# A change to a kernel

A Trainium2 kernel in raw Bass. Each change is traced through the code before it is run; then its result is given, and at the end why.

## The inputs

The reference program's inputs, by name, type and shape:

~~~text
x: float32 [12500, 64]
src: int32 [200000]
dst: int32 [200000]
edge_attr_2: float32 [200000, 2]
edge_type_8: int32 [200000]
L0_gnn_W1: float32 [9, 64, 64]
L0_gnn_root1: float32 [64, 64]
L0_gnn_b1: float32 [64]
L0_gnn_W2: float32 [9, 64, 64]
L0_gnn_root2: float32 [64, 64]
L0_gnn_b2: float32 [64]
L1_gnn_W1: float32 [8, 64, 64]
L1_gnn_root1: float32 [64, 64]
L1_gnn_b1: float32 [64]
L1_gnn_W2: float32 [8, 64, 64]
L1_gnn_root2: float32 [64, 64]
L1_gnn_b2: float32 [64]
~~~

## The kernel

This version passes the check below. Lines that stand in the diff are not repeated here, as marked.

~~~python
from contextlib import ExitStack
import concourse.bass as bass
from concourse import mybir
FP32 = mybir.dt.float32
INT32 = mybir.dt.int32
ALU = mybir.AluOpType
ACT = mybir.ActivationFunctionType
AX = mybir.AxisListType
NODES, EDGES, D = 12500, 200000, 64
P = 128
WINDOW = 128
ROWS = -(-NODES // P)
NODES_UP = ROWS * P
GROUP = 14
CHUNK = 2
CHUNKS = GROUP // CHUNK
GROUPS = -(-EDGES // (P * GROUP))
PAIRS = GROUPS // 2
TILES = GROUPS * GROUP
ACC_ROWS = NODES_UP + WINDOW
SPLINE_K, RELATIONS = 9, 8
LAYER_K = [SPLINE_K, SPLINE_K, RELATIONS, RELATIONS]
# ... lines 23 to 33 stand in the diff
    with ctx:
        def sb(name, shape, dt=FP32):
# ... lines 36 to 51 stand in the diff
        A_sb = sb("A_sb", [P, SPLINE_K * D])
# ... lines 53 to 66 stand in the diff
        bias_sb = [sb(f"bias{l}", [P, D]) for l in range(LAYERS)]
        ident = sb("ident", [P, P])
        node_i = sb("node_i", [P, WINDOW], INT32)
        node = sb("node", [P, WINDOW])
        eps = sb("eps", [P, 1])
        zeros = sb("zeros", [P, D])
        least = sb("least", [P, 2, GROUPS])
        ends = sb("ends", [GROUPS, 2])
        ends_wide = sb("ends_wide", [GROUPS, 2, P])
        ends_i = sb("ends_i", [1, 2, GROUPS], INT32)
        span = sb("span", [1, GROUPS])
        tab = sb("tab", [1, GROUPS, 2], INT32)
        mean = sb("mean", [P, ROWS])
        var = sb("var", [P, ROWS])
        std = sb("std", [P, ROWS])
# ... lines 82 to 89 stand in the diff
        s_const = sem("s_const")
# ... lines 91 to 103 stand in the diff
        s_init = sem("s_init")
        s_acc_init = sem("s_acc_init")
        s_tab_min = sem("s_tab_min")
        s_tab_T = sem("s_tab_T")
        s_tab_ends = sem("s_tab_ends")
        s_tab_wide = sem("s_tab_wide")
        s_tab = sem("s_tab")
# ... lines 111 to 118 stand in the diff
        s_AT_sb = sem("s_AT_sb")
        s_O = sem("s_O")
        s_sum = sem("s_sum")
        s_acc_load = sem("s_acc_load")
        s_acc_store = sem("s_acc_store")
        s_out = sem("s_out")
        block = ctx.enter_context(nc.Block())
        def node_view(dram, a, b):
            return dram[0:NODES_UP, :].rearrange("(p r) f -> p r f", r=ROWS)[:, a:b, :]
        def counter(eng, name):
            reg = eng.alloc_register(name)
            eng.reg_mov(reg, 0)
# ... lines 131 to 155 stand in the diff
                    start = eng.value_load(tab[0:1, bass.ds(g, 1), 0:1].rearrange("p a b -> p (a b)"),
                                           min_val=0, max_val=NODES)
                    count = eng.value_load(tab[0:1, bass.ds(g, 1), 1:2].rearrange("p a b -> p (a b)"),
                                           min_val=1, max_val=MAX_PASSES)
                    eng.reg_mov(first_row, start)
# ... lines 161 to 185 stand in the diff
            eng.wait_ge(s_pool, 1)
# ... lines 187 to 195 stand in the diff
                        eng.wait_ge(s_index, group + 1)
# ... lines 197 to 203 stand in the diff
        def _(eng):
            eng.wait_ge(s_root_zero, 1)
            for l in range(LAYERS):
                full, rest = divmod(LAYER_K[l] * D, P)
                eng.dma_start(root_sb[l][0:D, 0:D], roots[l]).then_inc(s_weights, 16)
                eng.dma_start(root_sb[l][D:P, D:2 * D], roots[l]).then_inc(s_weights, 16)
                eng.dma_start(bias_sb[l][:, :], biases[l].rearrange("(a f) -> a f", a=1).to_broadcast([P, D]))\
                   .then_inc(s_weights, 16)
                eng.dma_start(W_sb[l][:, 0:full, :],
                              weights[l][0:full * P, :].rearrange("(c p) f -> p c f", p=P)).then_inc(s_weights, 16)
# ... lines 214 to 280 stand in the diff
        @block.tensor
        def _(eng):
# ... lines 283 to 290 stand in the diff
                for t in range(n):
                    r = b * BATCH + 2 * t
                    last = eng.transpose(AT[:, b % 2, t * P:(t + 1) * P],
                                         h[:, r:r + 2, :].rearrange("p r f -> p (r f)"), ident[:, :])
                last.then_inc(s_hT, 1)
            def root_batch(l, b):
                eng.wait_ge(s_hT_sb, l * BATCHES + b + 1)
                if b >= 2:
                    eng.wait_ge(s_init, l * BATCHES + b - 1)
                n = min(BATCH, ROWS - b * BATCH) // 2
                for t in range(n):
                    last = eng.matmul(O[:, b % 2, t * 2 * D:(t + 1) * 2 * D], hT_sb[:, b % 2, t * P:(t + 1) * P],
                                      root_sb[l][:, :], start=True, stop=True)
                last.then_inc(s_root, 1)
            def group_tables():
                eng.wait_ge(s_tab_min, 1)
                for i in range(2):
                    last = eng.transpose(AT[0:GROUPS, 0, i * P:(i + 1) * P], least[:, i, :], ident[:, :])
                last.then_inc(s_tab_T, 1)
                eng.wait_ge(s_tab_ends, 1)
                for i in range(2):
                    last = eng.matmul(O[:, 0, i * P:i * P + GROUPS], ends_wide[:, i, :], ident[0:GROUPS, 0:GROUPS],
                                      start=True, stop=True)
# ... lines 314 to 321 stand in the diff
                    last = eng.transpose(AT[0:rest, 1, 0:P], A_sb[:, full * P:full * P + rest], ident[:, :])
# ... lines 323 to 330 stand in the diff
                if rest:
                    last = eng.matmul(O[:, 0, 0:D], AT_sb[0:rest, full, :], W_sb[l][0:rest, full, :],
                                      start=False, stop=True)
                last.then_inc(s_O, 1)
            passes = counter(eng, "tensor_passes")
            for l in range(LAYERS):
                if l == 0:
                    group_tables()
# ... lines 339 to 373 stand in the diff
        @block.vector
        def _(eng):
            steps = [0]
            def step(ins):
                steps[0] += 1
                ins.then_inc(s_v, 1)
            def settled():
                eng.wait_ge(s_v, steps[0])
            for l in range(LAYERS):
                step(eng.memset(root_sb[l][:, :], 0.0))
# ... lines 384 to 399 stand in the diff
                    step(eng.tensor_scalar(mean[:, a:b], mean[:, a:b], 1.0 / D, None, MUL))
# ... lines 401 to 418 stand in the diff
                settled()
                by_group = rel[:, :].rearrange("p (g t) -> p g t", t=GROUP)
                step(eng.tensor_reduce(least[:, 0, :], by_group, AX.X, ALU.min))
                eng.tensor_reduce(least[:, 1, :], by_group, AX.X, MAX).then_inc(s_tab_min, 1)
                eng.wait_ge(s_tab_T, 1)
                step(eng.tensor_reduce(ends[:, 0:1], AT[0:GROUPS, 0, 0:P], AX.X, ALU.min))
                step(eng.tensor_reduce(ends[:, 1:2], AT[0:GROUPS, 0, P:2 * P], AX.X, MAX))
                settled()
                eng.tensor_copy(ends_wide[:, :, :], ends[:, :].unsqueeze(2).to_broadcast([GROUPS, 2, P]))\
                   .then_inc(s_tab_ends, 1)
                eng.wait_ge(s_tab_wide, 1)
                step(eng.tensor_tensor(by_group, by_group,
                                       O[:, 0, 0:GROUPS].unsqueeze(2).to_broadcast([P, GROUPS, GROUP]), SUB))
                step(eng.tensor_copy(ends_i[0:1, :, :],
                                     O[0:1, 0, 0:2 * P].rearrange("p (a g) -> p a g", a=2)[:, :, 0:GROUPS]))
                settled()
                step(eng.tensor_tensor(ends_i[0:1, 1, :], ends_i[0:1, 1, :], ends_i[0:1, 0, :], SUB))
                step(eng.tensor_copy(tab[0:1, :, 0], ends_i[0:1, 0, :]))
                settled()
                step(eng.tensor_scalar(ends_i[0:1, 1, :], ends_i[0:1, 1, :], WINDOW.bit_length() - 1, None,
                                       ALU.arith_shift_right))
                settled()
# ... lines 441 to 497 stand in the diff
                    eng.tensor_tensor(acc_init[:, r0:r1, :],
# ... lines 499 to 508 stand in the diff
                        count = eng.value_load(tab[0:1, bass.ds(g, 1), 1:2].rearrange("p a b -> p (a b)"),
# ... lines 510 to 520 stand in the diff
                                eng.tensor_tensor(S[:, t0:t1, :],
                                                  node[:, :].unsqueeze(1).to_broadcast([P, CHUNK, WINDOW]),
# ... lines 523 to 545 stand in the diff
def kernel(**inputs):
    import numpy as np
    import concourse.bacc as bacc
    from concourse.bass_utils import run_bass_kernel_spmd
    def by_tile(a, fill):
        a = np.asarray(a)
        up = np.full((TILES * P,) + a.shape[1:], fill, a.dtype)
        up[:EDGES] = a
        up = up.reshape((GROUPS, P, GROUP) + a.shape[1:])
        return np.ascontiguousarray(np.moveaxis(up, 1, 0)).reshape((P, TILES) + a.shape[1:])
    x = np.zeros((NODES_UP, D), np.asarray(inputs["x"]).dtype)
    x[:NODES] = inputs["x"]
    arrays = {
        "x": x,
        "src": by_tile(inputs["src"], 0),
        "dst": by_tile(inputs["dst"], NODES),
        "attr": np.ascontiguousarray(np.moveaxis(by_tile(inputs["edge_attr_2"], 0), 2, 1)),
        "etype": by_tile(inputs["edge_type_8"], 0),
    }
    for part in ("L0", "L1"):
        for n in ("1", "2"):
            w = np.asarray(inputs[f"{part}_gnn_W{n}"])
            arrays[f"W_{part}_{n}"] = np.ascontiguousarray(w.reshape(-1, D))
            arrays[f"root_{part}_{n}"] = np.ascontiguousarray(inputs[f"{part}_gnn_root{n}"])
            arrays[f"b_{part}_{n}"] = np.ascontiguousarray(inputs[f"{part}_gnn_b{n}"])
    nc = bacc.Bacc("TRN2", target_bir_lowering=False, num_devices=1)
    aps = {name: nc.dram_tensor(name, a.shape, mybir.dt.from_np(a.dtype), kind="ExternalInput").ap()
           for name, a in arrays.items()}
    out = nc.dram_tensor("out", (NODES_UP, D), FP32, kind="ExternalOutput").ap()
    layers = [f"{part}_{n}" for part in ("L0", "L1") for n in ("1", "2")]
    gnn_kernel(nc, aps["x"], aps["src"], aps["dst"], aps["attr"], aps["etype"],
               [aps["W_" + s] for s in layers], [aps["root_" + s] for s in layers],
               [aps["b_" + s] for s in layers], out)
    got = run_bass_kernel_spmd(nc, [arrays], core_ids=[0])
    return got.results[0]["out"][:NODES]
~~~

## The check

Each version is built for the chip and then run in the instruction-level simulator with its race detector on. The run must end, and the outputs must be finite and agree with the reference within bounds. A version can fail by a data race, a semaphore race, a deadlock, NaN or inf, wrong values, a read of memory that it has not written, or a refusal by the build. The simulator fills memory that was never written with NaN and refuses most reads of bytes that still belong to an earlier tile.

## Change 1, to the kernel above

~~~diff
--- before.py
+++ after.py
@@ -23,11 +23,14 @@
 LAYERS = len(LAYER_K)
 LAST_N = 1 << 17
 MAX_PASSES = -(-(NODES + 1) // WINDOW)
-HALVES = [(0, 48), (48, ROWS)]
+PARTS = [(0, 24), (24, 48), (48, 72), (72, ROWS)]
+LONGEST = max(b - a for a, b in PARTS)
 BATCH = 8
 BATCHES = -(-ROWS // BATCH)
 EPS = 1e-5
 MUL, ADD, SUB, MAX = ALU.mult, ALU.add, ALU.subtract, ALU.max
+BANK = 512
+SPLITS = {SPLINE_K: 2, RELATIONS: 1}
 assert GROUPS % 2 == 0 and GROUP % CHUNK == 0
 def gnn_kernel(nc, x, src, dst, attr, etype, weights, roots, biases, out):
     ctx = ExitStack()
@@ -36,16 +39,17 @@
             return ctx.enter_context(nc.sbuf_tensor(name, shape, dt))
         def sem(name):
             return ctx.enter_context(nc.semaphore(name))
-        table = [nc.dram_tensor(f"table{l}", (NODES_UP, D), FP32, kind="Internal").ap() for l in range(LAYERS)]
+        table = {l: nc.dram_tensor(f"table{l}", (NODES_UP, D), FP32, kind="Internal").ap() for l in (0, 2)}
         acc = [nc.dram_tensor(f"acc{l}", (ACC_ROWS, D), FP32, kind="Internal").ap() for l in range(LAYERS)]
         xres = sb("xres", [P, ROWS, D])
         h = sb("h", [P, ROWS, D])
-        coef = sb("coef", [P, TILES, SPLINE_K])
+        basis = sb("basis", [P, 2, TILES, 3])
         rel = sb("rel", [P, TILES])
         srcs = sb("srcs", [P, TILES + 2 * GROUP], INT32)
-        etypes = sb("etypes", [P, TILES], INT32)
+        relation = sb("relation", [P, TILES])
         rows = sb("rows", [P, 2, GROUP, D])
         index = sb("index", [P, 2, GROUP], INT32)
+        coef = sb("coef", [P, GROUP, SPLINE_K])
         relq = sb("relq", [P, GROUP])
         S = sb("S", [P, GROUP, WINDOW])
         M = sb("M", [P, GROUP, SPLINE_K * D])
@@ -53,14 +57,12 @@
         AT_sb = sb("AT_sb", [P, 5, P])
         acc_in = sb("acc_in", [P, D])
         acc_sum = sb("acc_sum", [P, D])
+        acc_init = sb("acc_init", [P, ROWS, D])
         flat = M[:, :, :].rearrange("p t n -> p (t n)")
         attr_sb = flat[:, 0:2 * TILES].rearrange("p (a t) -> p a t", a=2)
-        dst_sb = flat[:, 2 * TILES:3 * TILES].bitcast(INT32)
-        squares = flat[:, 3 * TILES:3 * TILES + (ROWS - 48) * D]
-        S_flat = S[:, :, :].rearrange("p t n -> p (t n)")
-        basis = [[attr_sb[:, 0, :], flat[:, 2 * TILES:3 * TILES], flat[:, 3 * TILES:4 * TILES]],
-                 [attr_sb[:, 1, :], S_flat[:, 0:TILES], flat[:, 4 * TILES:5 * TILES]]]
-        acc_init = flat[:, 0:ROWS * D].rearrange("p (r f) -> p r f", f=D)
+        etype_sb = flat[:, 2 * TILES:3 * TILES].bitcast(INT32)
+        squares = [flat[:, 3 * TILES + i * LONGEST * D:3 * TILES + (i + 1) * LONGEST * D] for i in range(2)]
+        dst_sb = acc_init[:, :, :].rearrange("p r f -> p (r f)")[:, 0:TILES].bitcast(INT32)
         hT_sb = sb("hT_sb", [P, 2, 4 * P])
         W_sb = [sb(f"W{l}", [P, 5, D]) for l in range(LAYERS)]
         root_sb = [sb(f"root{l}", [P, 2 * D]) for l in range(LAYERS)]
@@ -82,8 +84,8 @@
         A = ctx.enter_context(nc.psum_tensor("A", [P, 2, 1024], FP32))
         AT = ctx.enter_context(nc.psum_tensor("AT", [P, 2, 512], FP32))
         O = ctx.enter_context(nc.psum_tensor("O", [P, 2, 512], FP32))
-        s_x = [sem(f"s_x{i}") for i in range(2)]
-        s_acc_back = [sem(f"s_acc_back{i}") for i in range(2)]
+        s_x = [sem(f"s_x{i}") for i in range(len(PARTS))]
+        s_acc_back = [sem(f"s_acc_back{i}") for i in range(len(PARTS))]
         s_edges = [sem(f"s_edges_{n}") for n in ("src", "dst", "attr", "type")]
         s_weights = sem("s_weights")
         s_root_zero = sem("s_root_zero")
@@ -91,13 +93,14 @@
         s_pool = sem("s_pool")
         s_node = sem("s_node")
         s_v = sem("s_v")
+        s_basis = sem("s_basis")
         s_centred = sem("s_centred")
         s_squares = sem("s_squares")
-        s_squares_used = sem("s_squares_used")
         s_var = sem("s_var")
         s_std = sem("s_std")
         s_h = sem("s_h")
         s_table = sem("s_table")
+        s_finished = sem("s_finished")
         s_hT = sem("s_hT")
         s_hT_sb = sem("s_hT_sb")
         s_root = sem("s_root")
@@ -111,8 +114,8 @@
         s_index = sem("s_index")
         s_gathered = [[sem(f"s_gathered{a}_{c}") for c in range(CHUNKS)] for a in range(2)]
         s_rel = sem("s_rel")
+        s_coef = sem("s_coef")
         s_vec_chunk = sem("s_vec_chunk")
-        s_act_chunk = sem("s_act_chunk")
         s_chunk_free = sem("s_chunk_free")
         s_A_sb = sem("s_A_sb")
         s_AT = sem("s_AT")
@@ -131,25 +134,28 @@
             return reg
         @block.sync
         def _(eng):
-            for i, (a, b) in enumerate(HALVES):
+            eng.dma_start(dst_sb, dst).then_inc(s_edges[1], 16)
+            for i, (a, b) in enumerate(PARTS):
                 eng.dma_start(xres[:, a:b, :], node_view(x, a, b)).then_inc(s_x[i], 16)
+                if i == 0:
+                    eng.dma_start(attr_sb, attr).then_inc(s_edges[2], 16)
+            eng.dma_start(etype_sb, etype).then_inc(s_edges[3], 16)
             eng.dma_start(srcs[:, 0:TILES], src).then_inc(s_edges[0], 16)
             eng.dma_start(srcs[:, TILES:], src[:, 0:2 * GROUP]).then_inc(s_edges[0], 16)
-            eng.dma_start(dst_sb, dst).then_inc(s_edges[1], 16)
-            eng.dma_start(attr_sb, attr).then_inc(s_edges[2], 16)
-            eng.dma_start(etypes[:, :], etype).then_inc(s_edges[3], 16)
+            eng.dma_start(acc_in[:, :], x[0:P, :]).then_inc(s_acc_load, 16)
             passes = counter(eng, "sync_passes")
             first_row = counter(eng, "sync_first_row")
             stores = counter(eng, "sync_stores")
             sums = counter(eng, "sync_sums")
             for l in range(LAYERS):
-                for i, (a, b) in enumerate(HALVES):
-                    eng.wait_ge(s_h, 2 * l + i + 1)
-                    eng.dma_start(node_view(table[l], a, b), h[:, a:b, :]).then_inc(s_table, 16)
+                if l in table:
+                    for i, (a, b) in enumerate(PARTS):
+                        eng.wait_ge(s_h, len(PARTS) * (l // 2) + i + 1)
+                        eng.dma_start(node_view(table[l], a, b), h[:, a:b, :]).then_inc(s_table, 16)
                 eng.wait_ge(s_init, BATCHES * (l + 1))
-                eng.dma_start(node_view(acc[l], 0, ROWS), acc_init).then_inc(s_acc_init, 16)
-                eng.dma_start(acc[l][NODES_UP:ACC_ROWS, :], zeros[:, :]).then_inc(s_acc_init, 16)
-                eng.wait_ge(s_acc_init, 32 * (l + 1))
+                eng.dma_start(node_view(acc[l], 0, ROWS), acc_init[:, :, :]).then_inc(s_acc_init, 16)
+                eng.dma_start(acc[l][NODES_UP:ACC_ROWS, :], zeros[:, :]).then_inc(s_acc_store, 16)
+                eng.wait_ge(s_acc_init, 16 * (l + 1))
                 if l == 0:
                     eng.wait_ge(s_tab, 1)
                 with eng.Fori(0, GROUPS) as g:
@@ -161,25 +167,27 @@
                     with eng.Fori(0, count):
                         n = eng.snap(passes, min_val=0, max_val=LAST_N)
                         window = acc[l][bass.ds(eng.snap(first_row, min_val=0, max_val=NODES), WINDOW), :]
-                        eng.reg_mov(stores, n * 16)
-                        eng.reg_mov(sums, n + (l + 1))
+                        eng.reg_mov(stores, n * 16 + 16 * (l + 1))
+                        eng.reg_mov(sums, n + (l + 2))
                         eng.wait_ge(s_acc_store, stores)
                         eng.wait_ge(s_sum, sums)
                         eng.dma_start(acc_in[:, :], window).then_inc(s_acc_load, 16)
-                        eng.wait_ge(s_sum, n + (l + 2))
+                        eng.wait_ge(s_sum, n + (l + 3))
                         eng.dma_start(window, acc_sum[:, :]).then_inc(s_acc_store, 16)
                         eng.reg_add(passes, passes, 1)
                         eng.reg_add(first_row, first_row, WINDOW)
-                stored = eng.snap(eng.snap(passes, min_val=0, max_val=LAST_N) * 16)
-                eng.wait_ge(s_acc_store, stored)
-                eng.wait_ge(s_table, 32 * (l + 1))
+                n = eng.snap(passes, min_val=0, max_val=LAST_N)
+                eng.reg_mov(stores, n * 16 + 16 * (l + 1))
+                eng.wait_ge(s_acc_store, stores)
+                eng.sem_inc(s_finished, 1)
+                eng.wait_ge(s_table, 16 * len(PARTS) * (l // 2 + 1))
                 eng.wait_ge(s_root, BATCHES * (l + 1))
-                for i, (a, b) in enumerate(HALVES):
+                for i, (a, b) in enumerate(PARTS):
                     eng.dma_start(h[:, a:b, :], node_view(acc[l], a, b)).then_inc(s_acc_back[i], 16)
-            for i, (a, b) in enumerate(HALVES):
-                eng.wait_ge(s_h, 2 * LAYERS + i + 1)
+            for i, (a, b) in enumerate(PARTS):
+                eng.wait_ge(s_h, 2 * len(PARTS) + i + 1)
                 eng.dma_start(node_view(out, a, b), h[:, a:b, :]).then_inc(s_out, 16)
-            eng.wait_ge(s_out, 32)
+            eng.wait_ge(s_out, 16 * len(PARTS))
         @block.gpsimd
         def _(eng):
             eng.memset(ident[:, :], 0.0).then_inc(s_pool, 1)
@@ -187,9 +195,28 @@
             eng.affine_select(out=ident[:, :], in_=ident[:, :], compare_op=ALU.not_equal, fill=1.0,
                               base=0, pattern=[[-1, P]], channel_multiplier=1).then_inc(s_const, 1)
             eng.iota(node_i[:, :], pattern=[[1, WINDOW]], base=0, channel_multiplier=0).then_inc(s_const, 1)
+            b0, b1, b2 = (basis[:, :, :, i] for i in range(3))
+            eng.wait_ge(s_edges[2], 16)
+            eng.tensor_scalar(b0, attr_sb, 0.5, None, MUL).then_inc(s_pool, 1)
+            eng.tensor_tensor(b1, attr_sb, attr_sb, MUL).then_inc(s_pool, 1)
+            eng.wait_ge(s_pool, 3)
+            eng.tensor_tensor(b2, b0, attr_sb, MUL).then_inc(s_pool, 1)
+            eng.tensor_tensor(b1, attr_sb, b1, SUB).then_inc(s_pool, 1)
+            eng.wait_ge(s_pool, 5)
+            eng.tensor_tensor(b0, b2, attr_sb, SUB).then_inc(s_pool, 1)
+            eng.tensor_scalar(b1, b1, 0.5, None, ADD).then_inc(s_basis, 1)
+            eng.wait_ge(s_pool, 6)
+            eng.tensor_scalar(b0, b0, 0.5, None, ADD).then_inc(s_basis, 1)
+            eng.wait_ge(s_edges[3], 16)
+            eng.tensor_copy(relation[:, :], etype_sb).then_inc(s_basis, 1)
             groups = counter(eng, "gpsimd_groups")
             for l in range(LAYERS):
-                eng.wait_ge(s_table, 32 * (l + 1))
+                if l in table:
+                    source = table[l]
+                    eng.wait_ge(s_table, 16 * len(PARTS) * (l // 2 + 1))
+                else:
+                    source = acc[l - 1]
+                    eng.wait_ge(s_finished, l)
                 with eng.Fori(0, PAIRS):
                     for side in range(2):
                         group = eng.snap(groups, min_val=0, max_val=LAYERS * GROUPS)
@@ -197,7 +224,7 @@
                         eng.reg_add(groups, groups, 1)
                         for t in range(GROUP):
                             eng.indirect_dma_start(
-                                rows[:, side, t, :], None, table[l],
+                                rows[:, side, t, :], None, source,
                                 bass.IndirectOffsetOnAxis(ap=index[:, side, t:t + 1], axis=0),
                             ).then_inc(s_gathered[side][t // CHUNK], 16)
         @block.scalar
@@ -214,67 +241,57 @@
                 if rest:
                     eng.dma_start(W_sb[l][0:rest, full, :], weights[l][full * P:, :]).then_inc(s_weights, 16)
             def norm(done):
-                for i, (a, b) in enumerate(HALVES):
-                    eng.wait_ge(s_centred, 2 * done + i + 1)
-                    if i or done:
-                        eng.wait_ge(s_squares_used, 2 * done + i)
-                    eng.activation(squares[:, 0:(b - a) * D], h[:, a:b, :].rearrange("p r f -> p (r f)"),
+                for i, (a, b) in enumerate(PARTS):
+                    count = len(PARTS) * done + i
+                    eng.wait_ge(s_centred, count + 1)
+                    if count >= 2:
+                        eng.wait_ge(s_var, count - 1)
+                    eng.activation(squares[i % 2][:, 0:(b - a) * D], h[:, a:b, :].rearrange("p r f -> p (r f)"),
                                    ACT.Square).then_inc(s_squares, 1)
-                for i, (a, b) in enumerate(HALVES):
-                    eng.wait_ge(s_var, 2 * done + i + 1)
+                for i, (a, b) in enumerate(PARTS):
+                    eng.wait_ge(s_var, len(PARTS) * done + i + 1)
                     eng.activation(std[:, a:b], var[:, a:b], ACT.Sqrt, bias=eps[:, 0:1], scale=1.0 / D)\
                        .then_inc(s_std, 1)
             def evacuate_A(l, n):
                 eng.wait_ge(s_chunk_free, n * CHUNKS + CHUNKS)
-                eng.wait_ge(s_AT, n + l)
-                eng.activation(A_sb[:, 0:LAYER_K[l] * D].unsqueeze(1),
-                               A[:, bass.ds((n + 1) % 2, 1), 0:LAYER_K[l] * D], ACT.Copy).then_inc(s_A_sb, 1)
+                eng.wait_ge(s_AT, n + (l + 1))
+                banks, width = SPLITS[LAYER_K[l]], LAYER_K[l] * D
+                eng.activation(A_sb[:, 0:width].rearrange("p (b n) -> p b n", b=banks),
+                               A[:, bass.ds((n + 1) % 2, 1), 0:banks * BANK]
+                               .rearrange("p a (b n) -> p (a b) n", b=banks)[:, :, 0:width // banks],
+                               ACT.Copy).then_inc(s_A_sb, 1)
             def evacuate_AT(l, n):
                 full, rest = divmod(LAYER_K[l] * D, P)
-                eng.wait_ge(s_AT, n + (l + 1))
-                eng.wait_ge(s_O, n + l)
+                eng.wait_ge(s_AT, n + (l + 2))
+                eng.wait_ge(s_O, n + (l + 1))
                 last = eng.activation(AT_sb[:, 0:full, :].rearrange("p c n -> p (c n)"),
                                       AT[:, 0, 0:full * P], ACT.Copy)
                 if rest:
                     last = eng.activation(AT_sb[0:rest, full, :], AT[0:rest, 1, 0:P], ACT.Copy)
                 last.then_inc(s_AT_sb, 1)
             eng.wait_ge(s_node, 1)
+            eng.sem_inc(s_A_sb, 1)
+            eng.sem_inc(s_AT_sb, 1)
             passes = counter(eng, "scalar_passes")
             for l in range(LAYERS):
-                if l in (0, 2):
+                if l in table:
                     norm(l // 2)
                 for b in range(BATCHES):
                     eng.wait_ge(s_hT, l * BATCHES + b + 1)
                     if b >= 2:
                         eng.wait_ge(s_root, l * BATCHES + b - 1)
                     w = min(BATCH, ROWS - b * BATCH) * D
-                    eng.activation(hT_sb[:, b % 2, 0:w], AT[:, b % 2, 0:w], ACT.Copy).then_inc(s_hT_sb, 1)
+                    eng.activation(hT_sb[:, b % 2, 0:w], AT[:, b % 2, 0:w], ACT.Relu).then_inc(s_hT_sb, 1)
                 if l == 0:
                     eng.wait_ge(s_tab, 1)
-                if l in (0, 2):
-                    eng.wait_ge(s_tab, 2 + l // 2)
-                eng.wait_ge(s_acc_init, 32 * (l + 1))
-                k = LAYER_K[l] - 1
-                with eng.Fori(0, PAIRS) as pair:
-                    for side in range(2):
-                        g = eng.snap(pair * 2 + side, min_val=0, max_val=GROUPS - 1)
-                        count = eng.value_load(tab[0:1, bass.ds(g, 1), 1:2].rearrange("p a b -> p (a b)"),
-                                               min_val=1, max_val=MAX_PASSES)
-                        tile0 = eng.snap(g * GROUP, min_val=0, max_val=TILES - GROUP)
-                        with eng.Fori(0, count):
-                            n = eng.snap(passes, min_val=0, max_val=LAST_N)
-                            for c in range(CHUNKS):
-                                eng.wait_ge(s_gathered[side][c], pair * (16 * CHUNK) + 16 * CHUNK * (l * PAIRS + 1))
-                                eng.wait_ge(s_chunk_free, n * CHUNKS + (c + 1))
-                                for t in range(c * CHUNK, (c + 1) * CHUNK):
-                                    eng.activation(M[:, t, k * D:(k + 1) * D], rows[:, side, t, :], ACT.Copy,
-                                                   scale=coef[:, bass.ds(tile0 + t, 1), k:k + 1]
-                                                   .rearrange("p a b -> p (a b)")).then_inc(s_act_chunk, 1)
-                                if c == 1:
-                                    evacuate_A(l, n)
-                                if c == 3:
-                                    evacuate_AT(l, n)
-                            eng.reg_add(passes, passes, 1)
+                with eng.Fori(0, GROUPS) as g:
+                    count = eng.value_load(tab[0:1, bass.ds(g, 1), 1:2].rearrange("p a b -> p (a b)"),
+                                           min_val=1, max_val=MAX_PASSES)
+                    with eng.Fori(0, count):
+                        n = eng.snap(passes, min_val=0, max_val=LAST_N)
+                        evacuate_A(l, n)
+                        evacuate_AT(l, n)
+                        eng.reg_add(passes, passes, 1)
                 n = eng.snap(passes, min_val=0, max_val=LAST_N)
                 evacuate_A(l, n)
                 evacuate_AT(l, n)
@@ -283,8 +300,11 @@
             eng.wait_ge(s_const, 2)
             eng.wait_ge(s_node, 1)
             def transpose_batch(l, b):
-                half = 0 if (b + 1) * BATCH <= HALVES[0][1] else 1
-                eng.wait_ge(s_h, 2 * l + half + 1)
+                part = next(i for i, (lo, hi) in enumerate(PARTS) if b * BATCH < hi)
+                if l in table:
+                    eng.wait_ge(s_h, len(PARTS) * (l // 2) + part + 1)
+                else:
+                    eng.wait_ge(s_acc_back[part], 16 * l)
                 if b >= 2:
                     eng.wait_ge(s_hT_sb, l * BATCHES + b - 1)
                 n = min(BATCH, ROWS - b * BATCH) // 2
@@ -314,8 +334,8 @@
                 last.then_inc(s_tab_wide, 1)
             def transpose_A(l, n):
                 full, rest = divmod(LAYER_K[l] * D, P)
-                eng.wait_ge(s_A_sb, n + (l + 1))
-                eng.wait_ge(s_AT_sb, n + l)
+                eng.wait_ge(s_A_sb, n + (l + 2))
+                eng.wait_ge(s_AT_sb, n + (l + 1))
                 for c in range(full):
                     last = eng.transpose(AT[:, 0, c * P:(c + 1) * P], A_sb[:, c * P:(c + 1) * P], ident[:, :])
                 if rest:
@@ -323,8 +343,8 @@
                 last.then_inc(s_AT, 1)
             def project(l, n):
                 full, rest = divmod(LAYER_K[l] * D, P)
-                eng.wait_ge(s_AT_sb, n + (l + 1))
-                eng.wait_ge(s_sum, n + l)
+                eng.wait_ge(s_AT_sb, n + (l + 2))
+                eng.wait_ge(s_sum, n + (l + 1))
                 for c in range(full):
                     last = eng.matmul(O[:, 0, 0:D], AT_sb[:, c, :], W_sb[l][:, c, :],
                                       start=(c == 0), stop=(c == full - 1 and not rest))
@@ -339,35 +359,35 @@
                     eng.wait_ge(s_tab, 1)
                     eng.wait_ge(s_weights, 16 * sum(4 + (k * D % P > 0) for k in LAYER_K))
                     eng.sem_inc(s_chunk_free, CHUNKS)
+                    eng.sem_inc(s_AT, 1)
+                    eng.sem_inc(s_O, 1)
                 transpose_batch(l, 0)
                 for b in range(BATCHES):
                     if b + 1 < BATCHES:
                         transpose_batch(l, b + 1)
                     root_batch(l, b)
-                width = LAYER_K[l] * D
-                with eng.Fori(0, PAIRS) as pair:
-                    for side in range(2):
-                        count = eng.value_load(tab[0:1, bass.ds(pair * 2 + side, 1), 1:2]
-                                               .rearrange("p a b -> p (a b)"), min_val=1, max_val=MAX_PASSES)
-                        with eng.Fori(0, count):
-                            n = eng.snap(passes, min_val=0, max_val=LAST_N)
-                            buf = eng.snap(n % 2, min_val=0, max_val=1)
-                            eng.wait_ge(s_A_sb, n + l)
-                            for c in range(CHUNKS):
-                                eng.wait_ge(s_vec_chunk, n * CHUNKS + (c + 1))
-                                eng.wait_ge(s_act_chunk, n * GROUP + CHUNK * (c + 1))
-                                for t in range(c * CHUNK, (c + 1) * CHUNK):
-                                    for lo in range(0, width, 512):
-                                        hi = min(width, lo + 512)
-                                        last = eng.matmul(A[:, bass.ds(buf, 1), lo:hi].rearrange("p a n -> p (a n)"),
-                                                          S[:, t, :], M[:, t, lo:hi],
-                                                          start=(t == 0), stop=(t == GROUP - 1))
-                                last.then_inc(s_chunk_free, 1)
-                                if c == 1:
-                                    transpose_A(l, n)
-                                if c == 3:
-                                    project(l, n)
-                            eng.reg_add(passes, passes, 1)
+                banks, width = SPLITS[LAYER_K[l]], LAYER_K[l] * D // SPLITS[LAYER_K[l]]
+                with eng.Fori(0, GROUPS) as g:
+                    count = eng.value_load(tab[0:1, bass.ds(g, 1), 1:2].rearrange("p a b -> p (a b)"),
+                                           min_val=1, max_val=MAX_PASSES)
+                    with eng.Fori(0, count):
+                        n = eng.snap(passes, min_val=0, max_val=LAST_N)
+                        buf = eng.snap(n % 2, min_val=0, max_val=1)
+                        eng.wait_ge(s_A_sb, n + (l + 1))
+                        for c in range(CHUNKS):
+                            eng.wait_ge(s_vec_chunk, n * CHUNKS + (c + 1))
+                            for t in range(c * CHUNK, (c + 1) * CHUNK):
+                                for i in range(banks):
+                                    last = eng.matmul(A[:, bass.ds(buf, 1), i * BANK:i * BANK + width]
+                                                      .rearrange("p a n -> p (a n)"),
+                                                      S[:, t, :], M[:, t, i * width:(i + 1) * width],
+                                                      start=(t == 0), stop=(t == GROUP - 1))
+                            last.then_inc(s_chunk_free, 1)
+                            if c == 1:
+                                transpose_A(l, n)
+                            if c == 3:
+                                project(l, n)
+                        eng.reg_add(passes, passes, 1)
                 n = eng.snap(passes, min_val=0, max_val=LAST_N)
                 transpose_A(l, n)
                 project(l, n)
@@ -384,16 +404,21 @@
             settled()
             eng.memset(eps[:, :], EPS).then_inc(s_root_zero, 1)
             eng.memset(zeros[:, :], 0.0)
-            eng.memset(acc_in[:, :], 0.0)
             eng.memset(A[:, :, :], 0.0).then_inc(s_node, 1)
             eng.wait_ge(s_const, 2)
             step(eng.tensor_copy(node[:, :], node_i[:, :]))
+            eng.sem_inc(s_sum, 1)
+            eng.sem_inc(s_rel, 1)
             def wide(v, n):
                 return v.unsqueeze(2).to_broadcast([P, v.shape[1], n])
             def norm(done):
-                for i, (a, b) in enumerate(HALVES):
+                for i, (a, b) in enumerate(PARTS):
                     if not done:
                         eng.wait_ge(s_x[i], 16)
+                    else:
+                        eng.wait_ge(s_acc_back[i], 16 * 2)
+                        step(eng.scalar_tensor_tensor(out=xres[:, a:b, :], in0=h[:, a:b, :], scalar=0.0,
+                                                      in1=xres[:, a:b, :], op0=MAX, op1=ADD))
                     settled()
                     step(eng.tensor_reduce(mean[:, a:b], xres[:, a:b, :], AX.X, ADD))
                     settled()
@@ -401,18 +426,25 @@
                     settled()
                     eng.tensor_tensor(h[:, a:b, :], xres[:, a:b, :], wide(mean[:, a:b], D), SUB)\
                        .then_inc(s_centred, 1)
-                for i, (a, b) in enumerate(HALVES):
-                    eng.wait_ge(s_squares, 2 * done + i + 1)
-                    eng.tensor_reduce(var[:, a:b], squares[:, 0:(b - a) * D].rearrange("p (r f) -> p r f", f=D),
-                                      AX.X, ADD).then_inc(s_squares_used, 1)
-                    eng.wait_ge(s_squares_used, 2 * done + i + 1)
-                    eng.sem_inc(s_var, 1)
-                for i, (a, b) in enumerate(HALVES):
-                    eng.wait_ge(s_std, 2 * done + i + 1)
-                    step(eng.reciprocal(std[:, a:b], std[:, a:b]))
-                    settled()
-                    eng.scalar_tensor_tensor(out=h[:, a:b, :], in0=h[:, a:b, :], scalar=0.0,
-                                             in1=wide(std[:, a:b], D), op0=MAX, op1=MUL).then_inc(s_h, 1)
+                    if i:
+                        variance(done, i - 1)
+                    if i > 1:
+                        scaled(done, i - 2)
+                variance(done, len(PARTS) - 1)
+                scaled(done, len(PARTS) - 2)
+                scaled(done, len(PARTS) - 1)
+            def variance(done, i):
+                a, b = PARTS[i]
+                eng.wait_ge(s_squares, len(PARTS) * done + i + 1)
+                eng.tensor_reduce(var[:, a:b], squares[i % 2][:, 0:(b - a) * D].rearrange("p (r f) -> p r f", f=D),
+                                  AX.X, ADD).then_inc(s_var, 1)
+            def scaled(done, i):
+                a, b = PARTS[i]
+                eng.wait_ge(s_std, len(PARTS) * done + i + 1)
+                step(eng.reciprocal(std[:, a:b], std[:, a:b]))
+                settled()
+                eng.scalar_tensor_tensor(out=h[:, a:b, :], in0=h[:, a:b, :], scalar=0.0,
+                                         in1=wide(std[:, a:b], D), op0=MAX, op1=MUL).then_inc(s_h, 1)
             def group_tables():
                 eng.wait_ge(s_edges[1], 16)
                 step(eng.tensor_copy(rel[:, :], dst_sb))
@@ -441,57 +473,34 @@
                 step(eng.tensor_scalar(span[0:1, :], ends_i[0:1, 1, :], 1.0, None, ADD))
                 settled()
                 eng.tensor_copy(tab[0:1, :, 1], span[0:1, :]).then_inc(s_tab, 1)
-            def spline_coef():
-                eng.wait_ge(s_edges[2], 16)
-                for a in range(2):
-                    v = attr_sb[:, a, :]
-                    step(eng.scalar_tensor_tensor(out=basis[a][2], in0=v, scalar=0.5, in1=v, op0=MUL, op1=MUL))
-                    step(eng.scalar_tensor_tensor(out=basis[a][1], in0=v, scalar=-1.0, in1=v, op0=MUL, op1=MUL))
-                    settled()
-                    step(eng.scalar_tensor_tensor(out=basis[a][1], in0=basis[a][1], scalar=0.5, in1=v,
-                                                  op0=ADD, op1=ADD))
-                    settled()
-                    step(eng.scalar_tensor_tensor(out=basis[a][0], in0=basis[a][2], scalar=0.5, in1=v,
-                                                  op0=ADD, op1=SUB))
-                settled()
-                for i in range(3):
-                    for j in range(3):
-                        last = eng.tensor_tensor(coef[:, :, 3 * i + j], basis[0][i], basis[1][j], MUL)
-                last.then_inc(s_tab, 1)
-            def relation_coef():
-                eng.wait_ge(s_edges[3], 16)
-                for r in range(RELATIONS):
-                    last = eng.tensor_scalar(coef[:, :, r], etypes[:, :], float(r), None, ALU.is_equal)
-                last.then_inc(s_tab, 1)
+            def group_coef(l, tile0):
+                if LAYER_K[l] == SPLINE_K:
+                    return eng.tensor_tensor(
+                        coef[:, :, :].rearrange("p t (i j) -> p t i j", j=3),
+                        basis[:, 0, bass.ds(tile0, GROUP), :].unsqueeze(3).to_broadcast([P, GROUP, 3, 3]),
+                        basis[:, 1, bass.ds(tile0, GROUP), :].unsqueeze(2).to_broadcast([P, GROUP, 3, 3]), MUL)
+                return eng.tensor_tensor(
+                    coef[:, :, 0:RELATIONS],
+                    relation[:, bass.ds(tile0, GROUP)].unsqueeze(2).to_broadcast([P, GROUP, RELATIONS]),
+                    node[:, 0:RELATIONS].unsqueeze(1).to_broadcast([P, GROUP, RELATIONS]), ALU.is_equal)
             def flush(l, n):
-                eng.wait_ge(s_O, n + (l + 1))
-                eng.wait_ge(s_acc_load, n * 16)
+                eng.wait_ge(s_O, n + (l + 2))
+                eng.wait_ge(s_acc_load, n * 16 + 16)
                 eng.tensor_tensor(acc_sum[:, :], O[:, 0, 0:D], acc_in[:, :], ADD).then_inc(s_sum, 1)
             passes = counter(eng, "vector_passes")
             for l in range(LAYERS):
                 if l == 0:
+                    group_tables()
+                    norm(0)
                     eng.wait_ge(s_edges[0], 32)
                     for side in range(2):
                         eng.tensor_copy(index[:, side, :], srcs[:, side * GROUP:(side + 1) * GROUP])\
                            .then_inc(s_index, 1)
-                    norm(0)
-                    group_tables()
-                    spline_coef()
-                else:
-                    for i, (a, b) in enumerate(HALVES):
-                        eng.wait_ge(s_acc_back[i], 16 * l)
-                        if l in (1, 3):
-                            eng.tensor_scalar(h[:, a:b, :], h[:, a:b, :], 0.0, None, MAX).then_inc(s_h, 1)
-                        else:
-                            step(eng.scalar_tensor_tensor(out=xres[:, a:b, :], in0=h[:, a:b, :], scalar=0.0,
-                                                          in1=xres[:, a:b, :], op0=MAX, op1=ADD))
-                    if l == 2:
-                        norm(1)
-                if l == 0:
-                    eng.wait_ge(s_tab, 2)
                     eng.wait_ge(s_weights, 16 * sum(4 + (k * D % P > 0) for k in LAYER_K))
                 if l == 2:
-                    relation_coef()
+                    norm(1)
+                if l:
+                    eng.wait_ge(s_acc_init, 16 * l)
                 for b in range(BATCHES):
                     eng.wait_ge(s_root, l * BATCHES + b + 1)
                     r0, r1 = b * BATCH, min(ROWS, (b + 1) * BATCH)
@@ -499,10 +508,9 @@
                                       O[:, b % 2, 0:(r1 - r0) * D].rearrange("p (r f) -> p r f", f=D),
                                       bias_sb[l][:, :].unsqueeze(1).to_broadcast([P, r1 - r0, D]), ADD)\
                        .then_inc(s_init, 1)
-                eng.wait_ge(s_acc_init, 32 * (l + 1))
-                if l in (0, 2):
-                    eng.wait_ge(s_tab, 2 + l // 2)
-                ks = LAYER_K[l] - 1
+                if l == 0:
+                    eng.wait_ge(s_basis, 3)
+                ks = LAYER_K[l]
                 with eng.Fori(0, PAIRS) as pair:
                     for side in range(2):
                         g = eng.snap(pair * 2 + side, min_val=0, max_val=GROUPS - 1)
@@ -510,11 +518,13 @@
                                                min_val=1, max_val=MAX_PASSES)
                         tile0 = eng.snap(g * GROUP, min_val=0, max_val=TILES - GROUP)
                         n = eng.snap(passes, min_val=0, max_val=LAST_N)
-                        eng.wait_ge(s_rel, n + g + l * GROUPS)
+                        eng.wait_ge(s_rel, n + g + (l * GROUPS + 1))
                         eng.tensor_copy(relq[:, :], rel[:, bass.ds(tile0, GROUP)]).then_inc(s_rel, 1)
+                        group_coef(l, tile0).then_inc(s_coef, 1)
                         with eng.Fori(0, count):
                             n = eng.snap(passes, min_val=0, max_val=LAST_N)
-                            eng.wait_ge(s_rel, n + g + (l * GROUPS + 1))
+                            eng.wait_ge(s_rel, n + g + (l * GROUPS + 2))
+                            eng.wait_ge(s_coef, g + (l * GROUPS + 1))
                             for c in range(CHUNKS):
                                 t0, t1 = c * CHUNK, (c + 1) * CHUNK
                                 eng.wait_ge(s_chunk_free, n * CHUNKS + (c + 1))
@@ -523,23 +533,24 @@
                                                   relq[:, t0:t1].unsqueeze(2).to_broadcast([P, CHUNK, WINDOW]),
                                                   ALU.is_equal)
                                 eng.wait_ge(s_gathered[side][c], pair * (16 * CHUNK) + 16 * CHUNK * (l * PAIRS + 1))
-                                eng.tensor_tensor(
-                                    M[:, t0:t1, 0:ks * D].rearrange("p t (k f) -> p t k f", f=D),
-                                    rows[:, side, t0:t1, :].unsqueeze(2).to_broadcast([P, CHUNK, ks, D]),
-                                    coef[:, bass.ds(tile0 + t0, CHUNK), 0:ks].unsqueeze(3)
-                                    .to_broadcast([P, CHUNK, ks, D]), MUL).then_inc(s_vec_chunk, 1)
+                                for t in range(t0, t1):
+                                    last = eng.scalar_tensor_tensor(
+                                        out=M[:, t, 0:ks * D].rearrange("p (k f) -> p k f", f=D),
+                                        in0=rows[:, side, t:t + 1, :].to_broadcast([P, ks, D]), scalar=0.0,
+                                        in1=coef[:, t, 0:ks].unsqueeze(2).to_broadcast([P, ks, D]),
+                                        op0=MAX, op1=MUL)
+                                last.then_inc(s_vec_chunk, 1)
                             flush(l, n)
                             eng.wait_ge(s_vec_chunk, n * CHUNKS + CHUNKS)
                             eng.tensor_scalar(relq[:, :], relq[:, :], float(WINDOW), None, SUB).then_inc(s_rel, 1)
                             eng.reg_add(passes, passes, 1)
                         n = eng.snap(passes, min_val=0, max_val=LAST_N)
-                        eng.wait_ge(s_act_chunk, n * GROUP)
                         eng.wait_ge(s_vec_chunk, n * CHUNKS)
                         eng.tensor_copy(index[:, side, :], srcs[:, bass.ds(tile0 + 2 * GROUP, GROUP)])\
                            .then_inc(s_index, 1)
                 n = eng.snap(passes, min_val=0, max_val=LAST_N)
                 flush(l, n)
-            for i, (a, b) in enumerate(HALVES):
+            for i, (a, b) in enumerate(PARTS):
                 eng.wait_ge(s_acc_back[i], 16 * LAYERS)
                 eng.tensor_tensor(h[:, a:b, :], xres[:, a:b, :], h[:, a:b, :], ADD).then_inc(s_h, 1)
     return nc
~~~

### Trace

1. The hunks, in order.
 - Constants: `HALVES` (2) becomes `PARTS` (4: 0-24, 24-48, 48-72, 72-98); `LONGEST` = 26, `BANK`, `SPLITS`.
 - SBUF: `basis`, `relation`, a small `coef` and a real `acc_init` are added; the large `coef` and `etypes` go; `squares` becomes two buffers in `M`; `dst_sb` moves into `acc_init`; `table` exists for layers 0 and 2 only.
 - Semaphores: `s_basis`, `s_finished`, `s_coef` are new; `s_squares_used`, `s_act_chunk` go; `s_x`, `s_acc_back` have four members.
 - Sync: new load order, an `acc_in` preload, shifted `s_sum`/`s_acc_store` counts, `s_finished`.
 - GpSimd: the spline basis and the relation cast, and gathers from `acc[l - 1]` in odd layers.
 - Scalar: `norm` over four parts, `evacuate_A` over two banks, ReLU in the `hT_sb` copy, no `M` work.
 - Tensor: two 288-column halves, shifted counts.
 - Vector: `norm` interleaved with `variance` and `scaled`, `group_coef`, all of `M`, shifted counts.

2. Do the overlays fit? GROUPS = ceil(200000/1792) = 112, TILES = 1568, ROWS = 98. `M` has 14*576 = 8064 floats per partition. `squares` starts at 3*1568 = 4704 and ends at 4704 + 2*1664 = 8032. It fits, clear of `attr_sb` (0-3136) and `etype_sb` (3136-4704). `dst_sb` takes 1568 of `acc_init`'s 6272 floats.

3. Does SBUF hold it? Bytes per partition: xres and h 50176; basis 37632; rel 6272; srcs 6384; relation 6272; rows 7168; index, coef and relq 672; S 7168; M 32256; A_sb and AT_sb 4864; acc_in and acc_sum 512; acc_init 25088; hT_sb 4096; weights, roots and biases 8192; ident, node_i and node 1536; eps and zeros 260; the table tensors 4168; mean, var and std 1176. The total is 203892. The Trainium skill (SBUF) gives about 208 KiB usable, 212992 bytes, so about 9 KB remain.

4. Does the GpSimd chain order its reads? `s_pool` is 1 after the ident memset; b0 and b1 bring it to 3, and `eng.wait_ge(s_pool, 3)` precedes b2 and the second b1. Those make 5, waited before b0 = b2 - attr and the final b1. b0's increment makes 6, waited before its `+ 0.5`. The inputs are behind `s_edges[2]` and `s_edges[3]`; every operand is in SBUF. `eng.wait_ge(s_basis, 3)` stands before the vector writes `M`. This closes.

5. Do the shifted pass counts agree? For l=0, n=0: `s_A_sb`, `s_AT_sb`, `s_AT`, `s_O`, `s_sum` each start at 1. The tensor engine waits `s_A_sb >= 1`, runs chunks 0 and 1, and `transpose_A` waits `s_A_sb >= 2`. Scalar raises it once `s_chunk_free` reaches 7 (the seed) and `s_AT >= 1`. `evacuate_AT` waits `s_AT >= 2`, `s_O >= 1`; `project` waits `s_AT_sb >= 2`, `s_sum >= 1`; `flush` waits `s_O >= 2` and `s_acc_load >= 16`, met by the preload. Sync waits `s_sum >= 2` before reloading `acc_in`, then `s_sum >= 3` before storing. At l=1 with N passes done, `flush` waits `s_O >= N+3`; the increments are 1 + (N+1) + 1 = N+3. The counts agree.

6. Are the two halves within banks? A half has 288 fp32 = 1152 bytes, starting at column 0 or 512 of a 1024-column buffer. Each matmul stays in one 2 KiB bank. A, AT and O take 4+2+2 = 8 banks. This closes.

7. Is the raw `acc[l - 1]` a sound gather source? Sync waits `s_acc_store >= n*16 + 16*(l+1)`, which counts the zeros store too, and then does `sem_inc(s_finished, 1)`; GpSimd waits `s_finished >= l`. The ReLU is in `op0=MAX` for `M` and in `ACT.Relu` for `hT_sb`. Values and order hold.

8. Now `norm(0)`, traced on both engines. Scalar's stream is Square 0, 1, 2, 3 and only afterwards Sqrt 0, 1, 2, 3. Each Square stands behind `eng.wait_ge(s_centred, count + 1)`, and from count 2 also `eng.wait_ge(s_var, count - 1)`. `s_std` is incremented only by `eng.activation(std[:, a:b], ..., ACT.Sqrt, ...).then_inc(s_std, 1)` in the second loop.
 - Vector i=0: centres part 0, `s_centred` = 1. Scalar runs Square 0, `s_squares` = 1.
 - Vector i=1: `s_centred` = 2; `variance(0, 0)` needs `s_squares >= 1`, met, `s_var` = 1. Scalar runs Square 1, `s_squares` = 2.
 - Vector i=2: `s_centred` = 3; `variance(0, 1)` needs `s_squares >= 2`, met, `s_var` = 2. Scalar's Square 2 needs `s_centred >= 3` and `s_var >= 1`, met.
 - Still i=2: `if i > 1: scaled(done, i - 2)` calls `scaled(0, 0)`, which does `eng.wait_ge(s_std, 1)`.

9. Can `s_std` reach 1 there? Scalar's next instruction is Square 3, behind `s_centred >= 4` and `s_var >= 2`. The second is met. The fourth `s_centred` increment belongs to vector i=3, behind the wait on `s_std` in the vector's own stream. Sqrt 0 is behind Square 3 in scalar's stream. Vector waits for Sqrt 0, Sqrt 0 for Square 3, Square 3 for the centring of part 3, and that for vector. The cycle is closed.

10. Could another increment or a different speed break it? `s_centred` is raised only by the vector subtraction; no printed `sem_inc` touches `s_std` or `s_centred`. The Trainium skill (architecture overview) gives each engine its own instruction stream, synchronized only through semaphores, so scalar's later Sqrt cannot pass its blocked wait. No timing changes the cycle. With two parts the old order would never have reached `scaled` inside the loop; four parts do, at i=2.

11. Does anything fail before this point? `group_tables` precedes `norm(0)`: it waits `s_edges[1]`, loaded first by sync, and its PE partner calls come before any `transpose_batch`. The preload of `acc_in` has no competing writer, since the memset is gone. The alternating `squares` buffers are guarded: Square 2 reuses buffer 0 after `s_var >= 1`, raised by the reduce that read it. `variance` now puts its increment on the reduce itself, before Sqrt reads `var`. No race is found on the way.

12. Weighing. Counts, space, banks and gather order close. One fault remains and it is certain on every schedule: in layer 0's first norm, vector stops on `s_std >= 1` with `s_centred` at 3, while scalar stops on `s_centred >= 4` before any Sqrt. Tensor waits on `s_h`, sync on `s_h` and GpSimd on `s_table`, all behind it. The forecast is a deadlock before any output is produced.

Verdict before the run: it deadlocks (chance of passing: 3 in 100).

### Result

The version deadlocked.

~~~text
DeadlockException: Deadlock detected!
simulate(): machine quiescent with 39 timeline(s) still parked — deadlock:
  core 0 I-1451: parked on SemWait { wait: SyncWait { sync_type: semaphore, id: 123, ant_name: Some("s_h"), wait_mode: sem_ge_imm, wait_value: Some(1), wait_reg: None }, receive_overhead_ns: 29 }
  core 0 I-2601: parked on SemWait { wait: SyncWait { sync_type: semaphore, id: 122, ant_name: Some("s_std"), wait_mode: sem_ge_imm, wait_value: Some(1), wait_reg: None }, receive_overhead_ns: 7 }
  core 0 I-472: parked on SemWait { wait: SyncWait { sync_type: semaphore, id: 124, ant_name: Some("s_table"), wait_mode: sem_ge_imm, wait_value: Some(6
~~~

## Trying a fix

Steps 8 to 10 found it. I-2601, waiting for `s_std` at 1, is vector's `scaled(0, 0)`; I-1451, waiting for `s_h` at 1, stands behind it, as does the `s_table` wait, where the message is cut. Scalar must issue each Sqrt right after the next part's Square; that keeps vector's interleaving.

~~~diff
--- before.py
+++ after.py
@@ -249,8 +249,12 @@
                     eng.activation(squares[i % 2][:, 0:(b - a) * D], h[:, a:b, :].rearrange("p r f -> p (r f)"),
                                    ACT.Square).then_inc(s_squares, 1)
-                for i, (a, b) in enumerate(PARTS):
-                    eng.wait_ge(s_var, len(PARTS) * done + i + 1)
-                    eng.activation(std[:, a:b], var[:, a:b], ACT.Sqrt, bias=eps[:, 0:1], scale=1.0 / D)\
-                       .then_inc(s_std, 1)
+                    if i:
+                        deviation(done, i - 1)
+                deviation(done, len(PARTS) - 1)
+            def deviation(done, i):
+                a, b = PARTS[i]
+                eng.wait_ge(s_var, len(PARTS) * done + i + 1)
+                eng.activation(std[:, a:b], var[:, a:b], ACT.Sqrt, bias=eps[:, 0:1], scale=1.0 / D)\
+                   .then_inc(s_std, 1)
             def evacuate_A(l, n):
                 eng.wait_ge(s_chunk_free, n * CHUNKS + CHUNKS)
~~~

Scalar now runs Square 0, Square 1, Sqrt 0, Square 2, Sqrt 1, Square 3, Sqrt 2, Sqrt 3. Sqrt 0 needs only `s_var` at 1, raised before `scaled(0, 0)`; Sqrt 1 likewise needs `variance(0, 1)`. Totals and both `squares` guards are unchanged, and `std` and `var` accesses in flight use disjoint parts. No space is added. The remaining risk is a race or wrong value in the never-reached passes or layer changes, whose printed counts agree. Chance of passing: 85 in 100.

The patched version passed the check.

The run confirms that the reordered scalar stream ends the cycle, in `norm(0)` and `norm(1)` alike; the patched version was not run on a chip. The patch cures the fault and gives up no part of the change: Squares 2 and 3 already waited for `s_var` 1 and 2. "Scalar must issue each Sqrt right after the next part's Square" is too strong. Moving the `scaled` calls behind vector's loop would also break the cycle, and Sqrt 3 has no next Square.

## Why change 1 failed

The rule is that each engine runs its own instruction stream and meets the others only through semaphores (the Trainium skill, architecture overview); the cycle itself comes from the code. Before the change, vector waited on `s_std` in a third loop, behind all centring and every variance, so scalar could finish its Squares first. A chip would hang too, since no timing breaks the cycle (not run).

The trace in hindsight. The forecast was right. Steps 8 and 9 decided it, and they hold. Recounted: 203892 bytes in step 3, `squares` ending at 8032 in step 2, `N+3` in step 5 and the semaphore values of step 8 all hold. The patched version keeps the layout, the shifted counts, the GpSimd chain and the gathers from `acc[l - 1]`, so the check found no fault in what steps 2 to 7 cover; that says nothing of a chip. The tensor side of `group_tables`, used in step 11, is printed in full across the kernel and the diff, and the parked wait on `s_std` shows that vector got past it.

To carry over. When one engine's loop is re-interleaved so that it waits on another engine's result inside the loop, write out both streams in order and check that the awaited instruction does not stand behind a wait that only a later instruction of the waiting stream can meet, whether in the same trip, in a later trip or after the loop.
